# Inverse-root path moved to one ScalarE activation, tap spreading and layout split into pieces and rescheduled across Pool, VectorE and ScalarE, and the last two units' normalization shared with VectorE

A Trainium2 kernel in raw Bass, reviewed for correctness before it was run.

## The reference

~~~python
import numpy as np
import jax
import jax.numpy as jnp
def _softmax(x, axis=-1):
    return jax.nn.softmax(x, axis=axis)
def _gelu(x):
    return jax.nn.gelu(x, approximate=True)
def _silu(x):
    return jax.nn.silu(x)
def _sigmoid(x):
    return jax.nn.sigmoid(x)
def _layernorm(x, axis=-1, eps=1e-5):
    m = jnp.mean(x, axis=axis, keepdims=True)
    v = jnp.var(x, axis=axis, keepdims=True)
    return (x - m) / jnp.sqrt(v + eps)
def _scatter_add(tgt, idx, src, axis=0):
    return tgt.at[idx].add(src)
def _segment_sum(src, seg, n):
    return jax.ops.segment_sum(src, seg, n)
kernel_name = 'mk_conv_preact_d1_conv_nchw384_624409'
def setup_inputs(seed: int = 0):
    np.random.seed(seed)
    _w = jnp.asarray
    def _rec_inputs():
        import jax
        import jax.numpy as jnp
        _gk = jax.random.key(seed)
        x = -0.0001476 + 0.9999 * jax.random.normal(jax.random.fold_in(_gk, 1), (32, 384, 56, 56), jnp.float32)
        return x
    x = _rec_inputs()
    def _L0_conv_setup():
        import jax, jax.numpy as jnp
        import numpy as np
        B, C, H, W = (32, 384, 56, 56)
        key = jax.random.key(seed)
        k1, k2, k3 = jax.random.split(key, 3)
        x = jax.random.normal(k1, (B, C, H, W), dtype=jnp.float32)
        weight = jax.random.normal(k2, (C, 1, H, 1), dtype=jnp.float32) * 0.02
        bias = jax.random.normal(k3, (C,), dtype=jnp.float32)
        return {'x': x, 'weight': weight, 'bias': bias}
    _L0_conv_all = _L0_conv_setup()
    _L0_conv_in = {k: v for k, v in _L0_conv_all.items() if k in ('weight', 'bias', )}
    del _L0_conv_all
    return {
        "x": x,
        "L0_conv_weight": _L0_conv_in["weight"],
        "L0_conv_bias": _L0_conv_in["bias"],
    }
def reference(x, L0_conv_weight, L0_conv_bias):
    import jax
    import jax.numpy as jnp
    def _L0_conv_ref(x, weight, bias):
        import jax, jax.numpy as jnp
        import numpy as np
        B, C, H, W = (32, 384, 56, 56)
        x_cat = jnp.concatenate([x, x[:, :, :-1, :]], axis=2)
        out = jax.lax.conv_general_dilated(x_cat, weight, window_strides=(1, 1), padding='VALID', dimension_numbers=('NCHW', 'OIHW', 'NCHW'), feature_group_count=x.shape[1])
        return out + bias[None, :, None, None]
    def _gn(v, G=32, eps=1e-5):
        B_, C_, H_, W_ = v.shape
        g = v.reshape(B_, G, C_ // G, H_, W_)
        m = jnp.mean(g, axis=(2, 3, 4), keepdims=True)
        s = jnp.var(g, axis=(2, 3, 4), keepdims=True)
        return ((g - m) / jnp.sqrt(s + eps)).reshape(v.shape)
    def _ln_c(v, eps=1e-6):
        m = jnp.mean(v, axis=1, keepdims=True)
        s = jnp.var(v, axis=1, keepdims=True)
        return (v - m) / jnp.sqrt(s + eps)
    def _ln_t(v, eps=1e-5):
        m = jnp.mean(v, axis=-1, keepdims=True)
        s = jnp.var(v, axis=-1, keepdims=True)
        return (v - m) / jnp.sqrt(s + eps)
    def _to_tokens(v):
        B_, C_, H_, W_ = v.shape
        return v.reshape(B_, C_, H_ * W_).transpose(0, 2, 1)
    def _from_tokens(t, like):
        B_, C_, H_, W_ = like.shape
        return t.transpose(0, 2, 1).reshape(B_, C_, H_, W_)
    x = x + _L0_conv_ref(_gn(x), L0_conv_weight, L0_conv_bias)
    return x
_drawn_inputs = setup_inputs
def setup_inputs(seed=0):
    import zlib
    import numpy as np
    out = dict(_drawn_inputs(seed))
    spreads = {}
    factors = {}
    for name, (base, spread) in spreads.items():
        noise = np.random.default_rng([zlib.crc32(name.encode()), seed]).standard_normal(out[name].shape)
        drawn = base * np.exp(spread * noise) if base else spread * noise
        out[name] = jnp.asarray(drawn.astype(out[name].dtype))
    for name, factor in factors.items():
        out[name] = (out[name] * factor).astype(out[name].dtype)
    return out
~~~

## The kernel before

This version passed the check below.

~~~python
import itertools
from contextlib import ExitStack
import concourse.bass as bass
from concourse import mybir
ALU = mybir.AluOpType
ACT = mybir.ActivationFunctionType
AXIS = mybir.AxisListType
F32 = mybir.dt.float32
B, C, H, W = 32, 384, 56, 56
GROUPS = 32
CG = C // GROUPS
EPS = 1e-5
PAR = 2
P = 128
SIDE = P // PAR
EDGE = SIDE - H
DATA = PAR * H
BP = 8
HALVES = 2
CH = CG // HALVES
ROW = CH * W
FREE = BP * ROW
N = BP * W
UNITS = GROUPS * B // (PAR * BP)
PER_GROUP = UNITS // GROUPS
COUNT = CG * H * W
SUBS = HALVES * BP * 2
BLOCK = SIDE * CG
RUN = H * CG
TAPS = PAR * BLOCK
SKIP = EDGE * CG
QUAD = 32
TURN = (H - QUAD) * CG
PER_CHUNK = P // QUAD
CHUNKS = GROUPS // PER_CHUNK
XS = 6
NS = 2
RS = 4
BANKS = 6
KEEP = 4
LEAD_STATS = 3
LEAD_COEF = 2
LEAD_NORM = 1
DVE_CH = (0, 2, 4, 6, 8, 10)
ACT_CH = (1, 3, 5, 7, 9, 11)
def through(channels, u, c):
    return u * len(channels) + sum(k <= c for k in channels)
def build(nc, x, taps, bias, out):
    with ExitStack() as ctx:
        def sb(name, shape):
            return ctx.enter_context(nc.sbuf_tensor(name, shape, F32))
        def psum(name, shape):
            return ctx.enter_context(nc.psum_tensor(name, shape, F32))
        def sem(name):
            return ctx.enter_context(nc.semaphore(name))
        xt = sb("xt", [P, XS, HALVES, FREE])
        xn = sb("xn", [P, NS, HALVES, FREE])
        kept = sb("kept", [P, KEEP, N])
        raw = sb("raw", [P, 2, RUN])
        runs = sb("runs", [P, 2, TAPS])
        bias_all = sb("bias_all", [P, C])
        neg_mean = sb("neg_mean", [P, P])
        avg = sb("avg", [P, P])
        avg_dev = sb("avg_dev", [P, P])
        eps = sb("eps", [P, 1])
        warm = sb("warm", [P, 1])
        three_halves = sb("three_halves", [P, BP])
        st = sb("st", [P, RS, HALVES, BP, 6])
        mpart = sb("mpart", [P, BP, 2])
        msum = sb("msum", [P, RS, BP])
        nmean = sb("nmean", [P, RS, BP])
        dev = sb("dev", [P, RS, SUBS])
        var = sb("var", [P, RS, BP])
        std = sb("std", [P, RS, BP])
        r0 = sb("r0", [P, RS, BP])
        hv = sb("hv", [P, BP])
        newt = sb("newt", [P, BP])
        rstd = sb("rstd", [P, RS, BP])
        shift = sb("shift", [P, RS, BP])
        conv = [psum(f"conv{p}", [P, 512]) for p in range(BANKS)]
        p_mean = psum("p_mean", [P, 512])
        p_var = psum("p_var", [P, 512])
        x_loaded = [[sem(f"x_loaded{s}_{h}") for h in range(HALVES)] for s in range(XS)]
        out_stored = [[sem(f"out_stored{s}_{h}") for h in range(HALVES)] for s in range(XS)]
        taps_loaded = [sem(f"taps_loaded{s}") for s in range(2)]
        taps_spread = sem("taps_spread")
        bias_loaded = sem("bias_loaded")
        consts_set = sem("consts_set")
        runs_zeroed = sem("runs_zeroed")
        taps_laid = sem("taps_laid")
        pool_link = sem("pool_link")
        stats_ready = sem("stats_ready")
        msum_ready = sem("msum_ready")
        mean_ready = sem("mean_ready")
        nmean_ready = sem("nmean_ready")
        dev_ready = sem("dev_ready")
        pvar_ready = sem("pvar_ready")
        var_ready = sem("var_ready")
        std_ready = sem("std_ready")
        r0_ready = sem("r0_ready")
        coef_ready = sem("coef_ready")
        norm_ready = sem("norm_ready")
        conv_ready = sem("conv_ready")
        dve_taken = sem("dve_taken")
        act_evicted = sem("act_evicted")
        pool_added = sem("pool_added")
        def channel_of(tile, slot, c):
            half = tile[0:P, slot, c // CH, :].rearrange("k (b c w) -> k b c w", b=BP, c=CH)
            return half[:, :, c % CH, :]
        def bias_of(u, c):
            k = u // PER_GROUP * CG + c
            return bias_all[:, k:k + 1]
        def kept_of(u, c):
            return kept[:, (through(ACT_CH, u, c) - 1) % KEEP, :].rearrange("k (b w) -> k b w", b=BP)
        def bank(c):
            return conv[c % BANKS][:, 0:N]
        def bank_bw(c):
            return bank(c).rearrange("k (b w) -> k b w", b=BP)
        block = ctx.enter_context(nc.Block())
        @block.sync
        def _(sp):
            def load(n, h):
                if n >= UNITS:
                    return
                if n >= XS:
                    sp.wait_ge(out_stored[n % XS][h], 16 * (n // XS))
                sp.dma_start(xt[:, n % XS, h, :], x[n, :, h, :]).then_inc(x_loaded[n % XS][h], 16)
            def load_taps(j):
                if j >= 2:
                    sp.wait_ge(taps_spread, PER_CHUNK * (j - 1))
                sp.dma_start(raw[:, j % 2, :], taps[j]).then_inc(taps_loaded[j % 2], 16)
            def store(u, h):
                last = (h + 1) * CH - 1
                sp.wait_ge(dve_taken, through(DVE_CH, u, last))
                sp.wait_ge(pool_added, through(ACT_CH, u, last))
                sp.dma_start(out[u, :, h, :], xt[EDGE:EDGE + DATA, u % XS, h, :]).then_inc(out_stored[u % XS][h], 16)
            for h in range(HALVES):
                load(0, h)
            for h in range(HALVES):
                load(1, h)
            load_taps(0)
            sp.dma_start(bias_all[:], bias.broadcast_to([P, C])).then_inc(bias_loaded, 16)
            for n in range(2, XS):
                for h in range(HALVES):
                    load(n, h)
            load_taps(1)
            for u in range(UNITS):
                for h in range(HALVES):
                    store(u, h)
                    j = u // (PER_CHUNK * PER_GROUP) + 2
                    if h == 1 and u % (PER_CHUNK * PER_GROUP) == (PER_CHUNK - 1) * PER_GROUP and j < CHUNKS:
                        load_taps(j)
                    if u >= 1:
                        load(u - 1 + XS, h)
            for s in range(XS):
                for h in range(HALVES):
                    sp.wait_ge(out_stored[s][h], 16 * len(range(s, UNITS, XS)))
        @block.gpsimd
        def _(pool):
            link = itertools.count(1)
            def chained(ins):
                ins.then_inc(pool_link, 1)
                pool.wait_ge(pool_link, next(link))
            chained(nc.gpsimd.memset(neg_mean[:], -1.0 / (H * SUBS // BP)))
            chained(nc.gpsimd.memset(avg[:], 1.0 / COUNT))
            chained(nc.gpsimd.memset(avg_dev[:], 1.0 / (H * SUBS // BP)))
            for m in (neg_mean, avg, avg_dev):
                chained(nc.gpsimd.memset(m[:, 0:EDGE], 0.0))
                chained(nc.gpsimd.memset(m[:, EDGE + DATA:P], 0.0))
                for first in (EDGE, SIDE):
                    cols = m[:, first:first + H]
                    chained(nc.gpsimd.affine_select(out=cols, in_=cols, compare_op=ALU.is_ge, fill=0.0,
                                                    base=-first, pattern=[[0, H]], channel_multiplier=1))
                    chained(nc.gpsimd.affine_select(out=cols, in_=cols, compare_op=ALU.is_ge, fill=0.0,
                                                    base=first + H - 1, pattern=[[0, H]], channel_multiplier=-1))
            nc.gpsimd.memset(three_halves[:], 1.5).then_inc(consts_set, 1)
            pool.wait_ge(consts_set, 2)
            def add_means(n):
                r = n % RS
                pool.wait_ge(stats_ready, n + 1)
                chained(nc.gpsimd.tensor_tensor(
                    mpart[:], st[:, r, 0, :, :].rearrange("k b (e f) -> k b e f", e=2)[:, :, :, 1],
                    st[:, r, 1, :, :].rearrange("k b (e f) -> k b e f", e=2)[:, :, :, 1], ALU.add))
                nc.gpsimd.tensor_tensor(msum[:, r, :], mpart[:, :, 0], mpart[:, :, 1], ALU.add
                                        ).then_inc(msum_ready, 1)
            def deviations(n):
                r = n % RS
                pool.wait_ge(nmean_ready, n + 1)
                d = dev[:, r, :].rearrange("k (h b e) -> k h b e", h=HALVES, b=BP)
                for h in range(HALVES):
                    means = st[:, r, h, :, :].rearrange("k b (e f) -> k b e f", e=2)[:, :, :, 1]
                    nm = nmean[:, r, :].rearrange("k (b o) -> k b o", o=1).broadcast_to([P, BP, 2])
                    ins = nc.gpsimd.tensor_tensor(d[:, h], means, nm, ALU.add)
                    ins.then_inc(pool_link, 1)
                    top = next(link)
                pool.wait_ge(pool_link, top)
                nc.gpsimd.tensor_tensor(dev[:, r, :], dev[:, r, :], dev[:, r, :], ALU.mult).then_inc(dev_ready, 1)
            def newton(n):
                r = n % RS
                pool.wait_ge(var_ready, n + 1)
                chained(nc.gpsimd.tensor_scalar(hv[:], var[:, r, :], EPS, -0.5, ALU.add, ALU.mult))
                pool.wait_ge(r0_ready, n + 1)
                chained(nc.gpsimd.tensor_tensor(newt[:], r0[:, r, :], r0[:, r, :], ALU.mult))
                chained(nc.gpsimd.tensor_tensor(newt[:], newt[:], hv[:], ALU.mult))
                chained(nc.gpsimd.tensor_tensor(newt[:], newt[:], three_halves[:], ALU.add))
                chained(nc.gpsimd.tensor_tensor(rstd[:, r, :], newt[:], r0[:, r, :], ALU.mult))
                nc.gpsimd.tensor_tensor(shift[:, r, :], nmean[:, r, :], rstd[:, r, :], ALU.mult
                                        ).then_inc(coef_ready, 1)
            def spread(g):
                j = g // PER_CHUNK
                if g % PER_CHUNK == 0:
                    pool.wait_ge(taps_loaded[j % 2], 16 * (j // 2 + 1))
                if g >= 2:
                    pool.wait_ge(conv_ready, (g - 1) * PER_GROUP * CG)
                else:
                    pool.wait_ge(runs_zeroed, 1)
                q = g % PER_CHUNK * QUAD
                near = runs[SIDE:SIDE + QUAD, g % 2, BLOCK:BLOCK + RUN]
                far = runs[SIDE + QUAD:P, g % 2, BLOCK:BLOCK + RUN]
                chained(nc.gpsimd.tensor_copy(near, raw[q:q + QUAD, j % 2, :]))
                chained(nc.gpsimd.tensor_copy(far[:, 0:RUN - TURN], raw[q:q + QUAD, j % 2, TURN:RUN]))
                nc.gpsimd.tensor_copy(far[:, RUN - TURN:RUN], raw[q:q + QUAD, j % 2, 0:TURN]).then_inc(taps_spread, 1)
                pool.wait_ge(taps_spread, g + 1)
            def add_x(u, c):
                pool.wait_ge(act_evicted, through(ACT_CH, u, c))
                cell = channel_of(xt, u % XS, c)
                nc.gpsimd.tensor_tensor(cell, cell, kept_of(u, c), ALU.add).then_inc(pool_added, 1)
            for n in range(LEAD_COEF):
                add_means(n)
                deviations(n)
                newton(n)
                pool.wait_ge(coef_ready, n + 1)
                spread(n)
            add_means(LEAD_COEF)
            for u in range(UNITS):
                n = u + LEAD_COEF
                add_x(u, ACT_CH[0])
                if n < UNITS:
                    deviations(n)
                for c in ACT_CH[1:4]:
                    add_x(u, c)
                if n < UNITS:
                    newton(n)
                add_x(u, ACT_CH[4])
                if n + 1 < UNITS:
                    add_means(n + 1)
                add_x(u, ACT_CH[5])
                g = u // PER_GROUP + 1
                if u % PER_GROUP == 0 and 2 <= g < GROUPS:
                    pool.wait_ge(pool_added, through(ACT_CH, u, ACT_CH[5]))
                    spread(g)
        @block.vector
        def _(dve):
            nc.vector.memset(eps[:], EPS).then_inc(consts_set, 1)
            nc.vector.memset(runs[:], 0.0).then_inc(runs_zeroed, 1)
            def stats(n, k0, k1):
                for k in range(k0, k1):
                    h, b = k // BP, k % BP
                    if b == 0:
                        dve.wait_ge(x_loaded[n % XS][h], 16 * (n // XS) + 16)
                    ins = nc.vector.bn_stats(st[:, n % RS, h, b, :], xt[0:P, n % XS, h, b * ROW:(b + 1) * ROW])
                if k1 == HALVES * BP:
                    ins.then_inc(stats_ready, 1)
            def lay_out(g):
                dve.wait_ge(taps_spread, g + 1)
                side = runs[SIDE:P, g % 2, BLOCK:BLOCK + RUN]
                nc.vector.tensor_copy(runs[0:SIDE, g % 2, SKIP:RUN], side[:, SKIP:RUN])
                nc.vector.tensor_copy(runs[0:SIDE, g % 2, RUN:BLOCK], side[:, 0:SKIP]).then_inc(taps_laid, 1)
            def add_vars(n):
                dve.wait_ge(pvar_ready, n + 1)
                parts = p_var[:, n % RS * SUBS:(n % RS + 1) * SUBS]
                nc.vector.tensor_reduce(var[:, n % RS, :], parts.rearrange("k (h b e) -> k b h e", h=HALVES, b=BP),
                                        AXIS.XY, ALU.add).then_inc(var_ready, 1)
            def invert(n):
                dve.wait_ge(std_ready, n + 1)
                nc.vector.reciprocal(r0[:, n % RS, :], std[:, n % RS, :]).then_inc(r0_ready, 1)
            def take(u, c):
                dve.wait_ge(conv_ready, u * CG + c + 1)
                cell = channel_of(xt, u % XS, c)
                nc.vector.scalar_tensor_tensor(out=cell, in0=bank_bw(c), scalar=bias_of(u, c), in1=cell,
                                               op0=ALU.add, op1=ALU.add).then_inc(dve_taken, 1)
            ALL = HALVES * BP
            stats(0, 0, ALL)
            stats(1, 0, ALL // 2)
            add_vars(0)
            stats(1, ALL // 2, ALL * 3 // 4)
            invert(0)
            stats(1, ALL * 3 // 4, ALL)
            lay_out(0)
            stats(2, 0, ALL // 2)
            add_vars(1)
            stats(2, ALL // 2, ALL * 3 // 4)
            invert(1)
            stats(2, ALL * 3 // 4, ALL)
            dve.wait_ge(bias_loaded, 16)
            ends = (3, 6, 8, 11, 13, 16)
            for u in range(UNITS):
                for k, c in enumerate(DVE_CH):
                    if u + LEAD_STATS < UNITS:
                        stats(u + LEAD_STATS, ends[k - 1] if k else 0, ends[k])
                    take(u, c)
                    if k == 1 and u % PER_GROUP == PER_GROUP - 1 and u + 1 < UNITS:
                        lay_out((u + 1) // PER_GROUP)
                    if u + LEAD_COEF < UNITS:
                        if k == 3:
                            add_vars(u + LEAD_COEF)
                        if k == 4:
                            invert(u + LEAD_COEF)
        @block.scalar
        def _(act):
            def negmean(n):
                act.wait_ge(mean_ready, n + 1)
                nc.scalar.copy(nmean[:, n % RS, :], p_mean[:, n % RS * BP:(n % RS + 1) * BP]
                               ).then_inc(nmean_ready, 1)
            def root(n):
                act.wait_ge(var_ready, n + 1)
                nc.scalar.activation(std[:, n % RS, :], var[:, n % RS, :], ACT.Sqrt, bias=eps[:, 0:1]
                                     ).then_inc(std_ready, 1)
            def normalize(n, b0, b1):
                if b0 == 0:
                    act.wait_ge(coef_ready, n + 1)
                    if n >= NS:
                        act.wait_ge(conv_ready, (n - NS + 1) * CG)
                for b in range(b0, b1):
                    part = slice(b * ROW, (b + 1) * ROW)
                    ins = nc.scalar.activation(xn[:, n % NS, :, part], xt[0:P, n % XS, :, part], ACT.Identity,
                                               scale=rstd[:, n % RS, b:b + 1], bias=shift[:, n % RS, b:b + 1])
                if b1 == BP:
                    ins.then_inc(norm_ready, 1)
            def evict(u, c):
                act.wait_ge(conv_ready, u * CG + c + 1)
                if through(ACT_CH, u, c) > KEEP:
                    act.wait_ge(pool_added, through(ACT_CH, u, c) - KEEP)
                nc.scalar.activation(kept_of(u, c), bank_bw(c), ACT.Identity, bias=bias_of(u, c)
                                     ).then_inc(act_evicted, 1)
            act.wait_ge(consts_set, 2)
            nc.scalar.activation(warm[:], eps[:], ACT.Sqrt)
            negmean(0)
            root(0)
            negmean(1)
            normalize(0, 0, 2)
            root(1)
            normalize(0, 2, BP)
            act.wait_ge(bias_loaded, 16)
            for u in range(UNITS):
                n, m = u + LEAD_NORM, u + LEAD_COEF
                if n < UNITS:
                    normalize(n, 0, 2)
                evict(u, ACT_CH[0])
                if m < UNITS:
                    negmean(m)
                if n < UNITS:
                    normalize(n, 2, 4)
                evict(u, ACT_CH[1])
                if n < UNITS:
                    normalize(n, 4, 5)
                evict(u, ACT_CH[2])
                if n < UNITS:
                    normalize(n, 5, 7)
                evict(u, ACT_CH[3])
                if m < UNITS:
                    root(m)
                if n < UNITS:
                    normalize(n, 7, BP)
                for c in ACT_CH[4:]:
                    evict(u, c)
        @block.tensor
        def _(pe):
            def mean(n):
                pe.wait_ge(msum_ready, n + 1)
                nc.tensor.matmul(p_mean[:, n % RS * BP:(n % RS + 1) * BP], neg_mean[:], msum[:, n % RS, :],
                                 start=True, stop=True).then_inc(mean_ready, 1)
            def variance(n):
                r = n % RS
                dst = p_var[:, r * SUBS:(r + 1) * SUBS]
                squares = st[:, r].rearrange("k h b (e f) -> k (h b e) f", e=2)[:, :, 2]
                pe.wait_ge(dev_ready, n + 1)
                nc.tensor.matmul(dst, avg[:], squares, start=True, stop=False)
                nc.tensor.matmul(dst, avg_dev[:], dev[:, r, :], start=False, stop=True).then_inc(pvar_ready, 1)
            def convolve(u, c):
                if c == 0:
                    pe.wait_ge(norm_ready, u + 1)
                    if u % PER_GROUP == 0:
                        pe.wait_ge(taps_laid, u // PER_GROUP + 1)
                before = u * CG + c - BANKS
                if before >= 0:
                    v, k = before // CG, before % CG
                    if k in DVE_CH:
                        pe.wait_ge(dve_taken, through(DVE_CH, v, k))
                    else:
                        pe.wait_ge(act_evicted, through(ACT_CH, v, k))
                lay = runs[:, u // PER_GROUP % 2, :].rearrange("k (m c) -> k m c", c=CG)
                nc.tensor.matmul(bank(c), lay[:, :, c], channel_of(xn, u % NS, c), start=True, stop=True
                                 ).then_inc(conv_ready, 1)
            pe.wait_ge(consts_set, 2)
            for n in range(LEAD_COEF):
                mean(n)
                variance(n)
            for u in range(UNITS):
                n = u + LEAD_COEF
                for c in range(CG):
                    convolve(u, c)
                    if n < UNITS:
                        if c == 2:
                            mean(n)
                        if c == 5:
                            variance(n)
def kernel(x, L0_conv_weight, L0_conv_bias):
    import numpy as np
    import concourse.bacc as bacc
    from concourse.bass_utils import run_bass_kernel_spmd
    x = np.asarray(x)
    xs = x.reshape(PER_GROUP, BP, PAR, GROUPS, HALVES, CH, H, W).transpose(3, 0, 2, 6, 4, 1, 5, 7)
    xs = np.ascontiguousarray(xs).reshape(UNITS, PAR, H, HALVES, FREE)
    padded = np.zeros((UNITS, P, HALVES, FREE), np.float32)
    padded[:, EDGE:SIDE] = np.roll(xs[:, 0], -EDGE, axis=1)
    padded[:, SIDE:SIDE + H] = xs[:, 1]
    w = np.asarray(L0_conv_weight).reshape(GROUPS, CG, H)
    lag = (np.arange(QUAD)[:, None] - np.arange(H)[None, :]) % H
    ws = np.ascontiguousarray(np.take(w, lag, axis=2).transpose(0, 2, 3, 1).reshape(CHUNKS, P, RUN))
    bs = np.ascontiguousarray(np.asarray(L0_conv_bias).reshape(1, C))
    nc = bacc.Bacc("TRN2", target_bir_lowering=False, num_devices=1)
    arrays = {"x": padded, "taps": ws, "bias": bs}
    aps = [nc.dram_tensor(k, a.shape, F32, kind="ExternalInput").ap() for k, a in arrays.items()]
    out = nc.dram_tensor("out", (UNITS, DATA, HALVES, FREE), F32, kind="ExternalOutput").ap()
    build(nc, *aps, out)
    got = run_bass_kernel_spmd(nc, [arrays], core_ids=[0]).results[0]["out"]
    got = got.reshape(UNITS, PAR, H, HALVES, FREE)
    got = np.stack([np.roll(got[:, 0], EDGE, axis=1), got[:, 1]], axis=1)
    got = got.reshape(GROUPS, PER_GROUP, PAR, H, HALVES, BP, CH, W).transpose(1, 5, 2, 0, 4, 6, 3, 7)
    return np.ascontiguousarray(got).reshape(B, C, H, W)
~~~

## The change

The change shortens the coefficient chain by letting ScalarE produce the reciprocal root directly with `ACT.Abs_reciprocal_sqrt`, which removes the `std` buffer and VectorE's reciprocal; the Newton step on Pool still refines it. Tap spreading is cut into two pieces so that Pool can interleave it with residual adds, and in the prologue both coefficient sets are produced before any spreading. The short end of the tap layout moves from VectorE to ScalarE under a new semaphore `ends_laid`. For the last two units, where VectorE no longer has statistics to compute, it normalizes half of the batch rows and signals `norm_shared`.

~~~diff
--- before.py
+++ after.py
@@ -40,8 +40,9 @@
 KEEP = 4
 LEAD_STATS = 3
 LEAD_COEF = 2
 LEAD_NORM = 1
+SHARED = (UNITS - 2, UNITS - 1)
 DVE_CH = (0, 2, 4, 6, 8, 10)
 ACT_CH = (1, 3, 5, 7, 9, 11)
 def through(channels, u, c):
     return u * len(channels) + sum(k <= c for k in channels)
@@ -70,9 +71,8 @@
         msum = sb("msum", [P, RS, BP])
         nmean = sb("nmean", [P, RS, BP])
         dev = sb("dev", [P, RS, SUBS])
         var = sb("var", [P, RS, BP])
-        std = sb("std", [P, RS, BP])
         r0 = sb("r0", [P, RS, BP])
         hv = sb("hv", [P, BP])
         newt = sb("newt", [P, BP])
         rstd = sb("rstd", [P, RS, BP])
@@ -87,20 +87,21 @@
         bias_loaded = sem("bias_loaded")
         consts_set = sem("consts_set")
         runs_zeroed = sem("runs_zeroed")
         taps_laid = sem("taps_laid")
+        ends_laid = sem("ends_laid")
         pool_link = sem("pool_link")
         stats_ready = sem("stats_ready")
         msum_ready = sem("msum_ready")
         mean_ready = sem("mean_ready")
         nmean_ready = sem("nmean_ready")
         dev_ready = sem("dev_ready")
         pvar_ready = sem("pvar_ready")
         var_ready = sem("var_ready")
-        std_ready = sem("std_ready")
         r0_ready = sem("r0_ready")
         coef_ready = sem("coef_ready")
         norm_ready = sem("norm_ready")
+        norm_shared = sem("norm_shared")
         conv_ready = sem("conv_ready")
         dve_taken = sem("dve_taken")
         act_evicted = sem("act_evicted")
         pool_added = sem("pool_added")
@@ -205,9 +206,9 @@
                 chained(nc.gpsimd.tensor_tensor(newt[:], newt[:], three_halves[:], ALU.add))
                 chained(nc.gpsimd.tensor_tensor(rstd[:, r, :], newt[:], r0[:, r, :], ALU.mult))
                 nc.gpsimd.tensor_tensor(shift[:, r, :], nmean[:, r, :], rstd[:, r, :], ALU.mult
                                         ).then_inc(coef_ready, 1)
-            def spread(g):
+            def spread(g, piece):
                 j = g // PER_CHUNK
                 if g % PER_CHUNK == 0:
                     pool.wait_ge(taps_loaded[j % 2], 16 * (j // 2 + 1))
                 if g >= 2:
@@ -216,40 +217,49 @@
                     pool.wait_ge(runs_zeroed, 1)
                 q = g % PER_CHUNK * QUAD
                 near = runs[SIDE:SIDE + QUAD, g % 2, BLOCK:BLOCK + RUN]
                 far = runs[SIDE + QUAD:P, g % 2, BLOCK:BLOCK + RUN]
-                chained(nc.gpsimd.tensor_copy(near, raw[q:q + QUAD, j % 2, :]))
-                chained(nc.gpsimd.tensor_copy(far[:, 0:RUN - TURN], raw[q:q + QUAD, j % 2, TURN:RUN]))
-                nc.gpsimd.tensor_copy(far[:, RUN - TURN:RUN], raw[q:q + QUAD, j % 2, 0:TURN]).then_inc(taps_spread, 1)
-                pool.wait_ge(taps_spread, g + 1)
+                if piece == 0:
+                    chained(nc.gpsimd.tensor_copy(near, raw[q:q + QUAD, j % 2, :]))
+                else:
+                    chained(nc.gpsimd.tensor_copy(far[:, 0:RUN - TURN], raw[q:q + QUAD, j % 2, TURN:RUN]))
+                    nc.gpsimd.tensor_copy(far[:, RUN - TURN:RUN], raw[q:q + QUAD, j % 2, 0:TURN]
+                                          ).then_inc(taps_spread, 1)
+                    pool.wait_ge(taps_spread, g + 1)
             def add_x(u, c):
                 pool.wait_ge(act_evicted, through(ACT_CH, u, c))
                 cell = channel_of(xt, u % XS, c)
                 nc.gpsimd.tensor_tensor(cell, cell, kept_of(u, c), ALU.add).then_inc(pool_added, 1)
             for n in range(LEAD_COEF):
                 add_means(n)
                 deviations(n)
                 newton(n)
-                pool.wait_ge(coef_ready, n + 1)
-                spread(n)
+            pool.wait_ge(coef_ready, LEAD_COEF)
+            for g in range(2):
+                spread(g, 0)
+                spread(g, 1)
             add_means(LEAD_COEF)
             for u in range(UNITS):
                 n = u + LEAD_COEF
+                g = u // PER_GROUP + 1
+                lays = u % PER_GROUP == 0 and 2 <= g < GROUPS
                 add_x(u, ACT_CH[0])
                 if n < UNITS:
                     deviations(n)
                 for c in ACT_CH[1:4]:
                     add_x(u, c)
+                    if c == ACT_CH[1] and lays:
+                        pool.wait_ge(pool_added, through(ACT_CH, u, c))
+                        spread(g, 0)
                 if n < UNITS:
                     newton(n)
                 add_x(u, ACT_CH[4])
                 if n + 1 < UNITS:
                     add_means(n + 1)
                 add_x(u, ACT_CH[5])
-                g = u // PER_GROUP + 1
-                if u % PER_GROUP == 0 and 2 <= g < GROUPS:
+                if lays:
                     pool.wait_ge(pool_added, through(ACT_CH, u, ACT_CH[5]))
-                    spread(g)
+                    spread(g, 1)
         @block.vector
         def _(dve):
             nc.vector.memset(eps[:], EPS).then_inc(consts_set, 1)
             nc.vector.memset(runs[:], 0.0).then_inc(runs_zeroed, 1)
@@ -263,85 +273,95 @@
                     ins.then_inc(stats_ready, 1)
             def lay_out(g):
                 dve.wait_ge(taps_spread, g + 1)
                 side = runs[SIDE:P, g % 2, BLOCK:BLOCK + RUN]
-                nc.vector.tensor_copy(runs[0:SIDE, g % 2, SKIP:RUN], side[:, SKIP:RUN])
-                nc.vector.tensor_copy(runs[0:SIDE, g % 2, RUN:BLOCK], side[:, 0:SKIP]).then_inc(taps_laid, 1)
+                nc.vector.tensor_copy(runs[0:SIDE, g % 2, SKIP:RUN], side[:, SKIP:RUN]).then_inc(taps_laid, 1)
             def add_vars(n):
                 dve.wait_ge(pvar_ready, n + 1)
                 parts = p_var[:, n % RS * SUBS:(n % RS + 1) * SUBS]
                 nc.vector.tensor_reduce(var[:, n % RS, :], parts.rearrange("k (h b e) -> k b h e", h=HALVES, b=BP),
                                         AXIS.XY, ALU.add).then_inc(var_ready, 1)
-            def invert(n):
-                dve.wait_ge(std_ready, n + 1)
-                nc.vector.reciprocal(r0[:, n % RS, :], std[:, n % RS, :]).then_inc(r0_ready, 1)
             def take(u, c):
                 dve.wait_ge(conv_ready, u * CG + c + 1)
                 cell = channel_of(xt, u % XS, c)
                 nc.vector.scalar_tensor_tensor(out=cell, in0=bank_bw(c), scalar=bias_of(u, c), in1=cell,
                                                op0=ALU.add, op1=ALU.add).then_inc(dve_taken, 1)
+            def normalize(n, b0, b1):
+                if b0 == BP // 2 and b1 > b0:
+                    dve.wait_ge(coef_ready, n + 1)
+                    dve.wait_ge(conv_ready, (n - NS + 1) * CG)
+                for b in range(b0, min(b1, BP)):
+                    part = slice(b * ROW, (b + 1) * ROW)
+                    for h in range(HALVES):
+                        ins = nc.vector.tensor_scalar(xn[:, n % NS, h, part], xt[0:P, n % XS, h, part],
+                                                      rstd[:, n % RS, b:b + 1], shift[:, n % RS, b:b + 1],
+                                                      ALU.mult, ALU.add)
+                    if b == BP - 1:
+                        ins.then_inc(norm_shared, 1)
             ALL = HALVES * BP
             stats(0, 0, ALL)
             stats(1, 0, ALL // 2)
             add_vars(0)
-            stats(1, ALL // 2, ALL * 3 // 4)
-            invert(0)
-            stats(1, ALL * 3 // 4, ALL)
+            stats(1, ALL // 2, ALL)
             lay_out(0)
             stats(2, 0, ALL // 2)
             add_vars(1)
-            stats(2, ALL // 2, ALL * 3 // 4)
-            invert(1)
-            stats(2, ALL * 3 // 4, ALL)
+            stats(2, ALL // 2, ALL)
             dve.wait_ge(bias_loaded, 16)
             ends = (3, 6, 8, 11, 13, 16)
             for u in range(UNITS):
                 for k, c in enumerate(DVE_CH):
                     if u + LEAD_STATS < UNITS:
                         stats(u + LEAD_STATS, ends[k - 1] if k else 0, ends[k])
                     take(u, c)
-                    if k == 1 and u % PER_GROUP == PER_GROUP - 1 and u + 1 < UNITS:
+                    if k == 3 and u % PER_GROUP == PER_GROUP - 1 and u + 1 < UNITS:
                         lay_out((u + 1) // PER_GROUP)
-                    if u + LEAD_COEF < UNITS:
-                        if k == 3:
-                            add_vars(u + LEAD_COEF)
-                        if k == 4:
-                            invert(u + LEAD_COEF)
+                    if u + LEAD_COEF < UNITS and k == 3:
+                        add_vars(u + LEAD_COEF)
+                    if u + LEAD_NORM in SHARED:
+                        normalize(u + LEAD_NORM, BP // 2 + max(k - 1, 0), BP // 2 + k)
         @block.scalar
         def _(act):
             def negmean(n):
                 act.wait_ge(mean_ready, n + 1)
                 nc.scalar.copy(nmean[:, n % RS, :], p_mean[:, n % RS * BP:(n % RS + 1) * BP]
                                ).then_inc(nmean_ready, 1)
             def root(n):
                 act.wait_ge(var_ready, n + 1)
-                nc.scalar.activation(std[:, n % RS, :], var[:, n % RS, :], ACT.Sqrt, bias=eps[:, 0:1]
-                                     ).then_inc(std_ready, 1)
+                nc.scalar.activation(r0[:, n % RS, :], var[:, n % RS, :], ACT.Abs_reciprocal_sqrt, bias=eps[:, 0:1]
+                                     ).then_inc(r0_ready, 1)
             def normalize(n, b0, b1):
                 if b0 == 0:
                     act.wait_ge(coef_ready, n + 1)
                     if n >= NS:
                         act.wait_ge(conv_ready, (n - NS + 1) * CG)
+                if n in SHARED:
+                    b1 = min(b1, BP // 2)
                 for b in range(b0, b1):
                     part = slice(b * ROW, (b + 1) * ROW)
                     ins = nc.scalar.activation(xn[:, n % NS, :, part], xt[0:P, n % XS, :, part], ACT.Identity,
                                                scale=rstd[:, n % RS, b:b + 1], bias=shift[:, n % RS, b:b + 1])
-                if b1 == BP:
+                if b0 < b1 and b1 == (BP // 2 if n in SHARED else BP):
                     ins.then_inc(norm_ready, 1)
             def evict(u, c):
                 act.wait_ge(conv_ready, u * CG + c + 1)
                 if through(ACT_CH, u, c) > KEEP:
                     act.wait_ge(pool_added, through(ACT_CH, u, c) - KEEP)
                 nc.scalar.activation(kept_of(u, c), bank_bw(c), ACT.Identity, bias=bias_of(u, c)
                                      ).then_inc(act_evicted, 1)
+            def lay_end(g):
+                act.wait_ge(taps_spread, g + 1)
+                side = runs[SIDE:P, g % 2, BLOCK:BLOCK + RUN]
+                nc.scalar.copy(runs[0:SIDE, g % 2, RUN:BLOCK], side[:, 0:SKIP]).then_inc(ends_laid, 1)
             act.wait_ge(consts_set, 2)
-            nc.scalar.activation(warm[:], eps[:], ACT.Sqrt)
+            nc.scalar.activation(warm[:], eps[:], ACT.Abs_reciprocal_sqrt)
             negmean(0)
             root(0)
             negmean(1)
             normalize(0, 0, 2)
             root(1)
             normalize(0, 2, BP)
+            lay_end(0)
             act.wait_ge(bias_loaded, 16)
             for u in range(UNITS):
                 n, m = u + LEAD_NORM, u + LEAD_COEF
                 if n < UNITS:
@@ -361,10 +381,12 @@
                 if m < UNITS:
                     root(m)
                 if n < UNITS:
                     normalize(n, 7, BP)
-                for c in ACT_CH[4:]:
-                    evict(u, c)
+                evict(u, ACT_CH[4])
+                if u % PER_GROUP == PER_GROUP - 1 and u + 1 < UNITS:
+                    lay_end((u + 1) // PER_GROUP)
+                evict(u, ACT_CH[5])
         @block.tensor
         def _(pe):
             def mean(n):
                 pe.wait_ge(msum_ready, n + 1)
@@ -379,10 +401,13 @@
                 nc.tensor.matmul(dst, avg_dev[:], dev[:, r, :], start=False, stop=True).then_inc(pvar_ready, 1)
             def convolve(u, c):
                 if c == 0:
                     pe.wait_ge(norm_ready, u + 1)
+                    if u in SHARED:
+                        pe.wait_ge(norm_shared, SHARED.index(u) + 1)
                     if u % PER_GROUP == 0:
                         pe.wait_ge(taps_laid, u // PER_GROUP + 1)
+                        pe.wait_ge(ends_laid, u // PER_GROUP + 1)
                 before = u * CG + c - BANKS
                 if before >= 0:
                     v, k = before // CG, before % CG
                     if k in DVE_CH:
~~~

## The check

The check is the build for the chip, then a run in the instruction-level simulator with its race detector on. The run must end, and the outputs must be finite and agree with the reference within bounds. The ways it can end:

A. it passes
B. a data race: two accesses to the same memory (SBUF, PSUM or DRAM) that nothing orders, a PSUM bank conflict among them
C. a semaphore race: a wait that different increments can meet, or an increment or clear that is not ordered with a wait and can change what the wait sees
D. deadlock or hang: instructions wait on each other for ever, whether the build finds the cycle, the simulator stops, or the run times out
E. NaN or inf turns up in an output or on the way
F. wrong values: finite, but they differ from the reference by more than the check allows
G. a read of memory that was never written or still holds another tile's data, or an access out of bounds
H. the build refuses the kernel: no space, an operand or instruction that the hardware rules do not allow, or a check of the builder such as low-precision accumulation
I. the chip stops the program with an error

## The review, before the run

The place that deserves the least trust is the prologue, where Pool's order changed and VectorE's order barely did.

**Prologue, Pool.** The order is now `add_means(0)`, `deviations(0)`, `newton(0)`, `add_means(1)`, `deviations(1)`, `newton(1)`, `pool.wait_ge(coef_ready, LEAD_COEF)`, and then the `spread` calls. `taps_spread` is incremented only in `spread(g, 1)`. Its first increment therefore follows all of `newton(1)`, which opens with `pool.wait_ge(var_ready, n + 1)`, a wait for 2.

**Prologue, VectorE.** The order is `stats(0)`, half of `stats(1)`, `add_vars(0)`, the rest of `stats(1)`, `lay_out(0)`, half of `stats(2)`, `add_vars(1)`. `lay_out(0)` opens with `dve.wait_ge(taps_spread, g + 1)`, a wait for 1. `var_ready` is incremented only by `add_vars`, so its second increment lies behind that wait.

**The cycle.** VectorE waits for `taps_spread` 1, which Pool gives only after `newton(1)`. Pool waits for `var_ready` 2, which VectorE gives only after `lay_out(0)`. Neither semaphore has another incrementer, and each engine's stream runs in order.

The old code ran `spread(n)` right after `newton(n)`. `spread(0)` then needed only `var_ready` 1, and VectorE passed `lay_out(0)`.

**Everything up to that point does run.**
- `stats_ready` reaches 2 before `lay_out(0)`.
- PE finishes `mean(1)` and `variance(1)`, so `pvar_ready` is 2.
- ScalarE passes `normalize(0, 0, 2)` on `coef_ready` 1 and then blocks in `root(1)` on `var_ready` 2.
- PE blocks in `convolve(0, 0)` on `norm_ready` 1.
- SP blocks in its first store on `dve_taken`.

All five streams stop, and no DMA in flight can release any of them.

**Other areas checked.**
- `r0` and `var` slot reuse: a slot returns after four units. The path from Pool `newton(n-4)` through `deviations(n)`, `dev_ready`, `pvar_ready` and `var_ready` orders the old reads before the new writes. This holds without `std_ready`, because Pool waits on `r0_ready`.
- `p_var` and `p_mean` banks: the next PE write follows Pool's wait on `var_ready` or `nmean_ready`, so it cannot meet the reader.
- `runs` in the main loop: `spread(g, ·)` waits `conv_ready` for (g-1)*24. `lay_out` and `lay_end` wait `taps_spread`, write disjoint columns, and PE waits both `taps_laid` and `ends_laid`. Each is incremented once per group.
- `raw`: `load_taps(j)` waits `taps_spread` for 4*(j-1). Piece 0 is chained before piece 1's increment, so the count still covers every read.
- `norm_ready` for units 62 and 63: the calls clamp to (0,2), (2,4), (4,4), (5,4), (7,4), so only one increments.
- `norm_shared`: at k=4 the range is 7 to 8, giving one increment per unit. At k=5 the range is empty.
- VectorE's share of `xn`: it waits `coef_ready` for n+1 and `conv_ready` for (n-1)*12. The rows are disjoint from ScalarE's.
- Numerics: `Abs_reciprocal_sqrt` takes var plus eps, positive everywhere including the padded lanes, and one Newton step follows. The ScalarE page in the Trainium skill warns about `Rsqrt` and `Reciprocal`, not this function. Whether the builder and simulator accept it is the only remaining build doubt.
- Operand rules: `tensor_scalar` gets two fp32 [P,1] scalars. The `lay_end` copy goes from partitions 64–127 to 0–63 with a single input.

The hang precedes every new main-loop path in the run, so, a refusal by the build aside, no fault there could appear first.

Chances: A 2%, B 2%, C 1%, D 91%, E 0.5%, F 0.5%, G 0.5%, H 2%, I 0.5%.

Forecast: D

## The result

The version deadlocked.

~~~text
DeadlockException: Deadlock detected!
simulate(): machine quiescent with 26 timeline(s) still parked — deadlock:
  core 0 I-3305: parked on SemWait { wait: SyncWait { sync_type: semaphore, id: 126, ant_name: Some("taps_spread"), wait_mode: sem_ge_imm, wait_value: Some(1), wait_reg: None }, receive_overhead_ns: 7 }
  core 0 I-3307: parked on DeviceAcquire { device: Engine { engine: DVE, component: WAIT_STAGE }, role: OTHER, parts: DeviceParts { mask: 65535, mode: 0 } }
  core 0 I-3308: parked on DeviceAcquire { device: Engine { engine: DVE, component: WAIT_STAGE }, role: OTHER, parts: DeviceParts { mask: 65535, mode: 0 } }
  core 0 I-3309: parked on DeviceAcquire { device: Engine { engine: DVE, component: WAIT_STAGE }, role: OTHER, parts: DeviceParts { mask: 65535, mode: 0 } }
  core 0 I-3310: parked on DeviceAcquire { device: Engine { engine: DVE, component: WAIT_STAGE }, role: OTHER, parts: DeviceParts { mask: 65535, mode: 0 } }
  core 0 I-3311: parked on DeviceAcquire { device: Engine { engine: DVE, component: WAIT_STAGE }, role: OTHER, parts: DeviceParts { mask: 65535, mode: 0 } }
  core 0 I-3312: parked on DeviceAcquire { device: Engine { engine: DVE, component: WAIT_STAGE }, role: OTHER, parts: DeviceParts { mask: 65535, mode: 0 } }
  core 0 I-3313: parked on DeviceAcquire { device: Engine { engine: DVE, component: WAIT_STAGE }, role: OTHER, parts: DeviceParts { mask: 65535, mode: 0 } }
  core 0 I-3314: parked on DeviceAcquire { device: Engine { engine: DVE, component: WAIT_STAGE }, role: OTHER, parts: DeviceParts { mask: 65535, mode: 0 } }
  core 0 I-3320: parked on DeviceAcquire { device: Engine { engine: DVE, component: ISSUE_QUEUE }, role: OTHER, parts: DeviceParts { mask: 65535, mode: 0 } }
  core 0 I-5413: parked on SemWait { wait: SyncWait { sync_type: semaphore, id: 139, ant_name: Some("var_ready"), wait_mode: sem_ge_imm, wait_value: Some(2), wait_reg: None }, receive_overhead_ns: 8 }
  core 0 I-5414: parked on DeviceAcquire { device: Engine { engine: Activation, component: WAIT_STAGE }, role: OTHER, parts: DeviceParts { mask: 65535, mode: 0 } }
  core 0 I-5415: parked on DeviceAcquire { device: Engine { engine: Activation, component: WAIT_STAGE }, role: OTHER, parts: DeviceParts { mask: 65535, mode: 0 } }
  core 0 I-5416: parked on DeviceAcquire { device: Engine { engine: Activation, component: WAIT_STAGE }, role: OTHER, parts: DeviceParts { mask: 65535, mode: 0 } }
  core 0 I-5417: parked on DeviceAcquire { device: Engine { engine: Activation, component: WAIT_STAGE }, r
~~~

## The repair

A later version passed the same check. Against the failing version:

~~~diff
--- before.py
+++ after.py
@@ -233,11 +233,14 @@
                 add_means(n)
                 deviations(n)
                 newton(n)
-            pool.wait_ge(coef_ready, LEAD_COEF)
-            for g in range(2):
-                spread(g, 0)
-                spread(g, 1)
+                if n == 0:
+                    pool.wait_ge(coef_ready, 1)
+                    spread(0, 0)
+                    spread(0, 1)
             add_means(LEAD_COEF)
+            pool.wait_ge(msum_ready, LEAD_COEF + 1)
+            spread(1, 0)
+            spread(1, 1)
             for u in range(UNITS):
                 n = u + LEAD_COEF
                 g = u // PER_GROUP + 1
~~~

## Why

**Order in code, VectorE.** The prologue runs `stats(0, 0, ALL)`, `stats(1, 0, ALL // 2)`, `add_vars(0)`, `stats(1, ALL // 2, ALL)`, `lay_out(0)`, `stats(2, 0, ALL // 2)`, `add_vars(1)`. `lay_out(0)` opens with `dve.wait_ge(taps_spread, g + 1)`, a wait for 1. `add_vars(1)` stands after it and gives the second increment of `var_ready`.

**Order in code, Pool.** The loop over `LEAD_COEF` runs `add_means`, `deviations` and `newton` for n = 0 and then n = 1. Only after the loop come `pool.wait_ge(coef_ready, LEAD_COEF)` and the `spread` calls. `newton(1)` opens with `pool.wait_ge(var_ready, n + 1)`, a wait for 2. `spread(0, 1)`, which stands after it, gives the first increment of `taps_spread`.

**The cycle.** VectorE at `lay_out(0)` waits for `taps_spread` 1, which Pool gives only beyond `newton(1)`. Pool at `newton(1)` waits for `var_ready` 2, which VectorE gives only beyond `lay_out(0)`. No other line increments either semaphore.

Pool does reach that wait. `stats_ready` becomes 2 before `lay_out(0)`, so `add_means(1)`, `mean(1)`, `negmean(1)`, `deviations(1)` and `variance(1)` all run. `pvar_ready` is then 2, but VectorE never gets to `add_vars(1)` to use it.

**The tool's message.** I-3305 is parked on `taps_spread` with value 1, and the lines after it are parked on the DVE wait stage and issue queue. This fits `lay_out(0)`.

I-5413 is parked on `var_ready` with value 2, followed by entries on the Activation wait stage. This fits `root(1)` on ScalarE, which is a victim: nothing VectorE or Pool waits for here is held by it. Its `lay_end(0)` stands later, so the parked `taps_spread` wait is not ScalarE's. The printed text breaks off before any Pool line, so Pool's half of the cycle is read from the code.

In the earlier version `spread(n)` followed `newton(n)` inside the loop. `taps_spread` 1 therefore needed only `var_ready` 1.

**The repair.** The lines that cure it are these, inside the loop:

- `if n == 0:`
- `pool.wait_ge(coef_ready, 1)`
- `spread(0, 0)`
- `spread(0, 1)`

The two calls under `if n == 0:` put the first increment of `taps_spread` before `newton(1)`; the `coef_ready` wait beside them is not what breaks the cycle. VectorE then passes `lay_out(0)`, reaches `add_vars(1)`, and Pool's wait for `var_ready` 2 is met. This removes the cycle itself and does not merely silence the check.

Placing `spread(1, ...)` after `add_means(LEAD_COEF)` is not what cures it. Apart from Pool's own wait at the end of `spread(1, 1)`, the first waits for `taps_spread` 2 are `lay_out(1)` and `lay_end(1)`, in trip u = 1 of the main loops. The later place adds no cycle: `add_means(2)` waits for `stats_ready` 3, which VectorE gives after `lay_out(0)` and `add_vars(1)`. The first now needs only `spread(0, 1)` from Pool, and the second needs `pvar_ready` 2, for which Pool's part ends with `deviations(1)`.

The wait `pool.wait_ge(msum_ready, LEAD_COEF + 1)` stands before `spread(1, 0)` as the `coef_ready` wait stands before `spread(0, 0)`: each waits for the last Pool instruction issued before it. No run shows whether it is needed.

The rest of the change is untouched by the repair and is in the version that passed: `Abs_reciprocal_sqrt` in place of root and reciprocal, the two-piece `spread`, `lay_end` on ScalarE, and the shared normalization. None of it caused the hang.

**Not settled.** No run shows the smaller repair that keeps `spread(1, ...)` directly after `newton(1)`. By the wait order it should also clear the cycle (not run).

## On a chip

It would hang on a chip too, since two engines' in-order streams would each wait on a semaphore that only the other's later instructions raise. This rests on the code and on the Trainium skill's page "Debugging Trainium Hangs", which lists unsatisfiable semaphore waits as a cause of kernel hangs; it was not run on a chip.

## The review in hindsight

The review was right in both cause and letter. The deciding step was to write out the prologue of Pool and of VectorE in code order and place each wait against the increment that meets it: "VectorE waits for `taps_spread` 1, which Pool gives only after `newton(1)`. Pool waits for `var_ready` 2, which VectorE gives only after `lay_out(0)`."

It also checked that the waits before the cycle are met, so that no earlier wait would be the one that stops the kernel. Its prediction that ScalarE would block in `root(1)` on `var_ready` 2 matches the parked Activation entries.

Its one open build doubt, whether `Abs_reciprocal_sqrt` would be accepted, was answered by the run. The failing version got past the build into the simulator, and the repaired version passed with that activation unchanged.

## What to carry to other kernels

When work in a software-pipelined prologue is moved out of a loop to after it, every increment in that work becomes later than all the waits of the remaining iterations. For each moved increment, find its first waiter on each engine and list what that engine still owes, directly or through a third engine, to the waits now standing in front of the increment. A prologue needs this check separately from the steady loop: here the hang came in the prologue, and the rescheduled main loop passed unchanged in the repaired version.
